# A change to a kernel

A Trainium2 kernel in Tile for eight cores. Each change is traced through the code before it is run; then its result is given, and at the end why.

## The inputs

From the reference program:

~~~python
kernel_name = 'mk_metaformer_d1_conv_nhwc384_1a5eb8'
_drawn_inputs = setup_float32
def setup_float32(seed: int = 0):
    np.random.seed(seed)
    _w = jnp.asarray
    def _rec_inputs():
        import jax
        import jax.numpy as jnp
        _gk = jax.random.key(0)
        x = -0.0005963 + 1.001 * jax.random.normal(jax.random.fold_in(_gk, 1), (8, 32, 32, 384), jnp.float32)
        return x
    x = _rec_inputs()
    def _L0_conv_setup():
        import jax, jax.numpy as jnp
        import numpy as np
        B, H, W, DIM = (8, 32, 32, 384)
        HEAD_DIM = 32
        NUM_HEADS = DIM // HEAD_DIM
        ATTN_DIM = NUM_HEADS * HEAD_DIM
        GP_NUM = 20
        key = jax.random.key(0)
        k1, k2, k3, k4 = jax.random.split(key, 4)
        x = jax.random.normal(k1, (B, H, W, DIM), dtype=jnp.float32)
        W_qkv = jax.random.normal(k2, (DIM, 3 * ATTN_DIM), dtype=jnp.float32) * DIM ** (-0.5)
        gp_w = jax.random.normal(k3, (GP_NUM, DIM), dtype=jnp.float32) * DIM ** (-0.5)
        t_param = jnp.ones((1,), dtype=jnp.float32)
        W_proj = jax.random.normal(k4, (ATTN_DIM, DIM), dtype=jnp.float32) * ATTN_DIM ** (-0.5)
        return {'x': x, 'W_qkv': W_qkv, 'gp_w': gp_w, 't_param': t_param, 'W_proj': W_proj}
    _L0_conv_all = _L0_conv_setup()
    _L0_conv_in = {k: v for k, v in _L0_conv_all.items() if k in ('W_qkv', 'gp_w', 't_param', 'W_proj', )}
    del _L0_conv_all
    def _L0_ffn_setup():
        import jax, jax.numpy as jnp
        import numpy as np
        D_MODEL = 384
        D_FF = 1536
        key = jax.random.key(0)
        k_x, k1, k2, k3, k4 = jax.random.split(key, 5)
        std = 0.02
        return {'x': jax.random.normal(k_x, (16, 2048, D_MODEL), dtype=jnp.float32), 'c_fc_1': std * jax.random.normal(k1, (1536, 32), dtype=jnp.float32), 'c_fc_2': std * jax.random.normal(k2, (1, 12), dtype=jnp.float32), 'c_proj_1': std * jax.random.normal(k3, (32, 1536), dtype=jnp.float32), 'c_proj_2': std * jax.random.normal(k4, (12, 1), dtype=jnp.float32)}
    _L0_ffn_all = _L0_ffn_setup()
    _L0_ffn_in = {k: v for k, v in _L0_ffn_all.items() if k in ('c_fc_1', 'c_fc_2', 'c_proj_1', 'c_proj_2', )}
    del _L0_ffn_all
    return {
        "x": x,
        "L0_conv_W_qkv": _L0_conv_in["W_qkv"],
        "L0_conv_gp_w": _L0_conv_in["gp_w"],
        "L0_conv_t_param": _L0_conv_in["t_param"],
        "L0_conv_W_proj": _L0_conv_in["W_proj"],
        "L0_ffn_c_fc_1": _L0_ffn_in["c_fc_1"],
        "L0_ffn_c_fc_2": _L0_ffn_in["c_fc_2"],
        "L0_ffn_c_proj_1": _L0_ffn_in["c_proj_1"],
        "L0_ffn_c_proj_2": _L0_ffn_in["c_proj_2"],
    }
def setup_float32(seed=0):
    import zlib
    import numpy as np
    out = dict(_drawn_inputs(seed))
    spreads = {}
    factors = {'L0_conv_gp_w': 8.0,
     'L0_ffn_c_fc_1': 8.0,
     'L0_ffn_c_fc_2': 8.0,
     'L0_ffn_c_proj_1': 8.0,
     'L0_ffn_c_proj_2': 8.0}
    for name, (base, spread) in spreads.items():
        noise = np.random.default_rng([zlib.crc32(name.encode()), seed]).standard_normal(out[name].shape)
        drawn = base * np.exp(spread * noise) if base else spread * noise
        out[name] = jnp.asarray(drawn.astype(out[name].dtype))
    for name, factor in factors.items():
        out[name] = (out[name] * factor).astype(out[name].dtype)
    return out
def setup_inputs():
    return {k: jnp.asarray(v).astype(jnp.bfloat16) for k, v in setup_float32(0).items()}
~~~

## The kernel

This version passes the check below.

~~~python
from concourse import bass, mybir
from concourse.masks import make_identity
from concourse.replica_groups import get_cc_xor_peer_info
BF = mybir.dt.bfloat16
F32 = mybir.dt.float32
AF = mybir.ActivationFunctionType
ALU = mybir.AluOpType
AX = mybir.AxisListType
NH = 12
NT = 8
GP = 20
SCALE = 32.0 ** -0.5
LEAD0 = 12
LEAD = 16
RAMP = (1, 9, 17, 25)
EARLY = 8
SEQ = [0, 2, 1, 3, 4, 6, 5, 7, 8, 10, 9, 11]
NDUP = 5
NWARM = 20
NKEEP = 128
PERM = [0, 2, 4, 6, 1, 3, 5, 7]
CHUNKS = [[0], [1], [2, 3], [4, 5], [6, 7]]
def input_shard_spec():
    return {"x": (("core_a", "core_b", "hbm"), None, None, None)}
def kernel(tc, ins, outs):
    nc = tc.nc
    x = ins["x"]
    out = outs[0]
    with tc.sbuf_pool(name="sb", bufs=1) as sb, tc.psum_pool(name="ps", bufs=2) as ps, \
            tc.sbuf_pool(name="wk", bufs=2) as wk:
        epool_cm = tc.sbuf_pool(name="ep", bufs=1)
        ep = epool_cm.__enter__()
        def pst(tag, dt=F32):
            n = 1024 if tag == "g" else 512
            return ps.tile([128, n if dt == F32 else 2 * n], dt, name="ps_" + tag, tag=tag,
                           bufs={"s": 3, "g": 2, "z": 1}[tag])
        xsb = sb.tile([128, NT, 416], BF, name="xsb")
        xv = x[0].rearrange("h w c -> (h w) c").rearrange("(t p) c -> p t c", p=128)
        tp = sb.tile([128, 1], BF, name="tp")
        wx = sb.tile([128, 3, 1184], BF, name="wx")
        gpin = sb.tile([GP, NH, 32], BF, name="gpin")
        wpx = sb.tile([128, 4, 416], BF, name="wpx")
        wpn = sb.tile([128, 3, 416], BF, name="wpn")
        f1 = sb.tile([128, 12, 32], BF, name="f1")
        p1 = sb.tile([32, 1536], BF, name="p1")
        c2 = sb.tile([32, 12], BF, name="c2")
        c2p = sb.tile([128, 12], BF, name="c2p")
        ms = tc.manual_schedule()
        ms.__enter__()
        nc.sync.dma_start(out=xsb[:, 0:2, 0:384], in_=xv[:, 0:2, :])
        nc.scalar.dma_start(out=xsb[:, 2:4, 0:384], in_=xv[:, 2:4, :])
        nc.sync.dma_start(out=xsb[:, 4:6, 0:384], in_=xv[:, 4:6, :])
        nc.scalar.dma_start(out=xsb[:, 6:8, 0:384], in_=xv[:, 6:8, :])
        nc.gpsimd.dma_start(out=tp[:], in_=ins["L0_conv_t_param"][:].unsqueeze(0).broadcast_to([128, 1]))
        nc.scalar.dma_start(out=gpin[:], in_=ins["L0_conv_gp_w"][:, :].flatten().rearrange("(h g d) -> g h d", h=NH, g=GP))
        nc.scalar.dma_start(out=c2[:], in_=ins["L0_ffn_c_fc_2"][:, :].broadcast_to([32, 12]))
        nc.sync.dma_start(out=wx[:, :, 0:1152], in_=ins["L0_conv_W_qkv"].rearrange("(k p) c -> p k c", p=128))
        nc.sync.dma_start(out=c2p[:], in_=ins["L0_ffn_c_proj_2"].rearrange("e o -> o e").broadcast_to([128, 12]))
        nc.sync.dma_start(out=wpn[:, :, 0:384], in_=ins["L0_conv_W_proj"].rearrange("(k p) c -> p k c", p=128))
        def late_loads():
            for q in range(4):
                nc.sync.dma_start(out=wpx[32 * q:32 * q + 32, :, 0:384],
                                  in_=ins["L0_conv_W_proj"][256:384, :].rearrange("(h d) c -> d h c", d=32))
            nc.sync.dma_start(out=f1[:], in_=ins["L0_ffn_c_fc_1"].rearrange("(i p) j -> p i j", p=128))
            nc.sync.dma_start(out=p1[:], in_=ins["L0_ffn_c_proj_1"][:, :])
        ident = sb.tile([128, 128], BF, name="ident")
        make_identity(nc, ident[:])
        mhalf = sb.tile([128, 4], F32, name="mhalf")
        nc.gpsimd.memset(mhalf[:], -0.5)
        mone = sb.tile([128, 4], F32, name="mone")
        nc.gpsimd.memset(mone[:], -1.0)
        ones = sb.tile([128, 32], BF, name="ones")
        nc.vector.memset(ones[:], 1.0)
        bd = sb.tile([128, 3, 4, GP], BF, name="bd")
        nc.vector.memset(bd[:], 0.0)
        gwt = sb.tile([128, NT, NH, 32], BF, name="gwt")
        nc.gpsimd.memset(gwt[:, :, :, GP:32], 0.0)
        gwzt = ep.tile([128, 2, 2, NT, 64], BF, name="gwzt")
        nc.vector.memset(gwzt[:], 0.0)
        epst = sb.tile([128, 1], F32, name="epst")
        nc.vector.memset(epst[:], 1e-6)
        tf = sb.tile([128, 4], F32, name="tf")
        rt = sb.tile([128, 1], F32, name="rt")
        dummy = sb.tile([128, 1], F32, name="dummy")
        nc.scalar.activation(tf[:, 0:1], tp[:], AF.Abs)
        nc.scalar.activation(tf[:, 1:2], tf[:, 0:1], AF.Exp, scale=-1.0)
        nc.scalar.activation(tf[:, 1:2], tf[:, 1:2], AF.Ln, bias=1.0)
        nc.scalar.activation(tf[:, 2:3], tp[:], AF.Relu)
        wz = ep.tile([128, 512], BF, name="wz")
        nc.vector.memset(wz[:], 0.0)
        pw = pst("g")
        def warm(n):
            for i in range(n):
                nc.tensor.matmul(pw[:, 0:512], lhsT=wz[:, 0:128], rhs=wz[:], start=True, stop=True)
        warm(NWARM)
        def warm_z(n):
            p = pst("z")
            for i in range(n):
                nc.tensor.matmul(p[:], lhsT=wz[:, 0:128], rhs=wz[:], start=True, stop=True)
        K1 = sb.tile([32, 32, 12], BF, name="K1")
        K2 = sb.tile([128, 32, 12], BF, name="K2")
        cs = sb.tile([32, 1], F32, name="cs")
        BDP = {}
        def make_bd(part):
            if part == 0:
                pg = BDP["p"] = pst("z", BF)
                for Q in range(3):
                    nc.tensor.transpose(pg[:, Q * 32:Q * 32 + GP],
                                        gpin[:, 4 * Q:4 * Q + 4, :].rearrange("g h d -> g (h d)"), ident[0:GP, 0:GP])
                return
            pg = BDP["p"]
            for j in range(4):
                r = slice(32 * j, 32 * j + 32)
                nc.vector.tensor_copy(bd[r, :, j, :], pg[r, 0:96].rearrange("p (q g) -> p q g", q=3)[:, :, 0:GP])
        def make_k():
            nc.vector.reduce_sum(cs[:], c2[:], axis=AX.X)
            nc.vector.tensor_scalar(cs[:], cs[:], 1.0 / 384.0, None, ALU.mult)
            nc.vector.tensor_scalar(K1[:], K1[:], cs[:], None, ALU.subtract)
        def make_m():
            pm = pst("z", BF)
            for kc in range(3):
                nc.tensor.transpose(pm[:, kc * 32:kc * 32 + 32],
                                    K1[:].rearrange("p j e -> p (j e)")[:, kc * 128:kc * 128 + 128], ident[0:32, 0:32])
            nc.vector.tensor_copy(wx[:, :, 1152:1184], pm[:, 0:96].rearrange("p (k j) -> p k j", k=3))
        mv = sb.tile([128, NT, 2], F32, name="mv")
        rstd = sb.tile([128, NT], F32, name="rstd")
        std = sb.tile([128, NT], F32, name="std")
        xh = sb.tile([128, NT, 384], BF, name="xh")
        xT = sb.tile([128, 3, 1024], BF, name="xT")
        pT = [pst("s", BF) for _ in range(3)]
        def l_stats(t):
            st = wk.tile([128, 6], F32, name="st", bufs=8)
            nc.vector.bn_stats(st[:], xsb[:, t, 0:384])
            return st
        def l_norm(t):
            nc.vector.tensor_scalar(xh[:, t, :], xsb[:, t, 0:384], mv[:, t, 0:1], rstd[:, t:t + 1], ALU.subtract, ALU.mult)
            for kc in range(3):
                nc.tensor.transpose(pT[kc][:, t * 128:(t + 1) * 128], xh[:, t, kc * 128:(kc + 1) * 128], ident[:])
        def l_rstd(a):
            nc.gpsimd.tensor_scalar(rstd[:, a], mv[:, a, 1], 1e-6, None, ALU.add)
            nc.gpsimd.tensor_tensor(rstd[:, a], rstd[:, a], mhalf[:, 0:4], ALU.pow)
        make_bd(0)
        sts = [l_stats(t) for t in range(4)]
        for t in range(4):
            nc.vector.bn_aggr(mv[:, t, :], sts[t][:])
        l_rstd(slice(0, 4))
        sts = [l_stats(t) for t in range(4, 8)]
        for t in range(4):
            nc.vector.bn_aggr(mv[:, 4 + t, :], sts[t][:])
        l_rstd(slice(4, 8))
        nc.gpsimd.affine_select(out=K1[:], in_=c2[:].unsqueeze(1).to_broadcast([32, 32, 12]), pattern=[[-1, 32], [0, 12]],
                                compare_op=ALU.is_equal, fill=0.0, base=0, channel_multiplier=1)
        for t in range(4):
            l_norm(t)
        make_bd(1)
        for t in range(4, 8):
            l_norm(t)
        warm(5)
        nc.scalar.activation(dummy[:], tf[:, 2:3], AF.Exp, scale=-1.0)
        nc.vector.tensor_copy(xT[:, 0, :], pT[0][:])
        nc.scalar.copy(xT[:, 1, :], pT[1][:])
        nc.vector.tensor_copy(xT[:, 2, :], pT[2][:])
        qkT = sb.tile([128, 3328], F32, name="qkT", tag="big", bufs=1)
        qkv_ = qkT[:].bitcast(BF)[:, 0:6144].rearrange("p (q w n) -> p q w n", q=3, w=2)
        qkR = ep.tile([128, 3, 2, 1024], BF, name="qkR")
        def rot_qk(Q):
            for a, b in ((0, 64), (64, 0)):
                nc.sync.dma_start(out=qkR[a:a + 64, Q, :, :], in_=qkv_[b:b + 64, Q, :, :])
        def qk_half(Q, w, half, tag, eng, p=None, po=0):
            if p is None:
                p = pst(tag)
            for kc in range(3):
                nc.tensor.matmul(p[:, po:po + 512], lhsT=wx[:, kc, w * 384 + Q * 128:w * 384 + Q * 128 + 128],
                                 rhs=xT[:, kc, half * 512:half * 512 + 512], start=(kc == 0), stop=(kc == 2))
            d = qkv_[:, Q, w, half * 512:half * 512 + 512]
            if eng == "a":
                nc.scalar.copy(d, p[:, po:po + 512])
            elif eng == "v":
                nc.vector.tensor_copy(d, p[:, po:po + 512])
        def qk_chunk(Q, w, c8):
            p = pst("s")
            for kc in range(3):
                nc.tensor.matmul(p[:, 0:128], lhsT=wx[:, kc, w * 384 + Q * 128:w * 384 + Q * 128 + 128],
                                 rhs=xT[:, kc, c8 * 128:c8 * 128 + 128], start=(kc == 0), stop=(kc == 2))
            nc.scalar.copy(qkv_[:, Q, w, c8 * 128:c8 * 128 + 128], p[:, 0:128])
        E = {}
        Z = {}
        GT = {}
        GZ = {}
        D = {}
        PVP = {}
        VV = {}
        nrm = sb.tile([128, 2, NH * NT], F32, name="nrm")
        rz = nrm[:, 0, :].rearrange("p (h t) -> p h t", h=NH)
        gwT = sb.tile([128, 3, 1024], BF, name="gwT")
        gwR = ep.tile([128, 3, 1024], BF, name="gwR")
        vsb = sb.tile([128, NT, 384], BF, name="vsb")
        outT = sb.tile([128, NH, 256], BF, name="outT")
        def s_half(h, mt, half):
            Q, j = divmod(SEQ[h], 4)
            src = qkv_
            if half == 0:
                E[h, mt] = ep.tile([128, 1024], BF, name="E", tag="E", bufs=29)
            elif h > 0 or mt >= NDUP:
                j = (j + 2) % 4
                src = qkR
            r = slice(32 * j, 32 * j + 32)
            p = pst("s")
            nc.tensor.matmul(p[:], lhsT=src[r, Q, 1, mt * 128:mt * 128 + 128],
                             rhs=src[r, Q, 0, half * 512:half * 512 + 512], start=True, stop=True)
            nc.scalar.activation(E[h, mt][:, half * 512:half * 512 + 512], p[:], AF.Exp, scale=SCALE)
        ZP = {}
        def zp_bank(w):
            if w not in ZP:
                ZP[w] = pst("z")
            return ZP[w]
        FRESH = {}
        def fresh(w):
            f = FRESH.setdefault(w, True)
            FRESH[w] = False
            return f
        def keep_warm(w, n):
            st = FRESH.get(w, True)
            nc.tensor.matmul(zp_bank(w)[:, 0:n], lhsT=wz[:, 0:128], rhs=wz[:, 0:n], start=st, stop=True,
                             skip_group_check=True)
        def z_part(h, mt):
            z = zp_bank(h - 2)
            st = fresh(h - 2)
            for nt in range(NT):
                nc.tensor.matmul(z[:, 256 + nt * 32:288 + nt * 32], lhsT=E[h, mt][:, nt * 128:nt * 128 + 128], rhs=ones[:],
                                 start=(st and nt == 0), stop=(mt == NT - 1), skip_group_check=True)
        def gz_buf(h):
            return gwzt[:, SEQ[h] % 2, (h // 4 * 2 + h % 2) % 2]
        def z_rec(h):
            nc.vector.reciprocal(rz[:, h, :], zp_bank(h - 2)[:, 256:512].rearrange("p (t c) -> p t c", c=32)[:, :, 0])
            o = 32 * (SEQ[h] % 2)
            nc.gpsimd.tensor_tensor(gz_buf(h)[:, :, o:o + GP], gwt[:, :, SEQ[h], 0:GP],
                                    rz[:, h, :].unsqueeze(2).to_broadcast([128, NT, GP]), ALU.mult)
        def z_tr(h, eng="a"):
            p = pst("s", BF)
            hi = SEQ[h] % 4 // 2
            for u in range(4):
                for half in range(2):
                    r = 64 * ((hi + half) % 2)
                    nc.tensor.transpose(p[r:r + 64, u * 128:u * 128 + 128], gz_buf(h)[:, 4 * half + u, :], ident[:],
                                        tile_position=(0, r))
            GT[h] = ep.tile([128, 512], BF, name="gzT", bufs=2)
            if eng == "a":
                nc.scalar.copy(GT[h][:], p[:, 0:512])
            else:
                nc.vector.tensor_copy(GT[h][:], p[:, 0:512])
        def g_half(h, mt, half):
            Q, j = divmod(SEQ[h], 4)
            src = gwT
            if half == 0:
                GZ[h, mt] = pst("g")
            else:
                j = (j + 2) % 4
                src = gwR
            r = slice(32 * j, 32 * j + 32)
            nc.tensor.matmul(GZ[h, mt][:, half * 512:half * 512 + 512], lhsT=src[r, Q, mt * 128:mt * 128 + 128],
                             rhs=GT[h][r, :], start=True, stop=True)
        def ttr(h, mt):
            if mt == 0:
                D[h] = wk.tile([128, NT], F32, name="D", bufs=3)
            e = E[h, mt]
            nc.vector.tensor_tensor_reduce(out=e[:], in0=GZ[h, mt][:], in1=e[:], scale=1.0, scalar=1e-8, op0=ALU.mult,
                                           op1=ALU.add, accum_out=D[h][:, mt:mt + 1])
        def vprep(h, a, b):
            rd = wk.tile([128, NT], F32, name="rd", bufs=3)
            n = b - a
            nc.gpsimd.tensor_tensor(rd[:, 0:n], D[h][:, a:b], mone[:, 0:n], ALU.pow)
            vv = wk.tile([128, 4, 32], BF, name="vv", bufs=3)
            nc.gpsimd.tensor_tensor(vv[:, 0:n, :], vsb[:, a:b, 32 * SEQ[h]:32 * SEQ[h] + 32],
                                    rd[:, 0:n].unsqueeze(2).to_broadcast([128, n, 32]), ALU.mult)
            for m in range(a, b):
                VV[h, m] = vv[:, m - a, :]
        def pv(h, mt):
            z = zp_bank(h)
            st = fresh(h)
            for q in range(4):
                nc.tensor.matmul(z[32 * q:32 * q + 32, 0:256], lhsT=VV[h, mt],
                                 rhs=E[h, mt][:, q * 256:q * 256 + 256], start=st, stop=(mt == NT - 1),
                                 tile_position=(0, 32 * q), skip_group_check=True)
        def pv_evac(h):
            nc.scalar.copy(outT[:, SEQ[h], :], zp_bank(h)[:, 0:256])
        LGE = {}
        def lg_part(Q, half, p=None, po=0, part=3):
            if p is None:
                p = pst("s")
            for u in range(4 if part & 1 else 0):
                t = 4 * half + u
                nc.tensor.matmul(p[:, po + u * 80:po + u * 80 + 80], lhsT=qkv_[:, Q, 0, t * 128:t * 128 + 128],
                                 rhs=bd[:, Q, :, :].rearrange("p j g -> p (j g)"), start=True, stop=True,
                                 skip_group_check=True)
            if not part & 2:
                return
            lg = wk.tile([128, 16, GP], BF, name="lge")
            nc.scalar.activation(lg[:].rearrange("p a g -> p (a g)"), p[:, po:po + 320], AF.Exp, scale=rt[:])
            LGE[Q, half] = lg
        gsum = nrm[:, 1, :].rearrange("p (q f a) -> p q f a", q=3, f=2)
        def lg_norm(Q, half):
            lg = LGE[Q, half]
            s = gsum[:, Q, half, :]
            nc.vector.reduce_sum(s, lg[:], axis=AX.X)
            nc.vector.reciprocal(s, s)
            nc.gpsimd.tensor_tensor(gwt[:, 4 * half:4 * half + 4, 4 * Q:4 * Q + 4, 0:GP],
                                    lg[:].rearrange("p (t j) g -> p t j g", t=4),
                                    s.rearrange("p (t j) -> p t j", t=4).unsqueeze(3).to_broadcast([128, 4, 4, GP]), ALU.mult)
        def lg_tr(Q, eng):
            p = pst("s", BF)
            for t in range(NT):
                nc.tensor.transpose(p[:, t * 128:t * 128 + 128],
                                    gwt[:, t, 4 * Q:4 * Q + 4, :].rearrange("p j g -> p (j g)"), ident[:])
            if eng == "a":
                nc.scalar.copy(gwT[:, Q, :], p[:])
            else:
                nc.vector.tensor_copy(gwT[:, Q, :], p[:])
            for a, b in ((0, 64), (64, 0)):
                nc.sync.dma_start(out=gwR[a:a + 64, Q, :], in_=gwT[b:b + 64, Q, :])
        nc.vector.tensor_tensor(tf[:, 1:2], tf[:, 1:2], tf[:, 2:3], ALU.add)
        nc.vector.reciprocal(rt[:], tf[:, 1:2])
        nc.vector.scalar_tensor_tensor(std[:], mv[:, :, 1], 1e-6, rstd[:], ALU.add, ALU.mult)
        make_k()
        pq = pst("g")
        pk = pst("g")
        qk_half(0, 0, 0, None, "a", pq, 0)
        qk_half(0, 1, 0, None, "v", pk, 0)
        qk_half(0, 0, 1, None, "a", pq, 512)
        qk_half(0, 1, 1, None, "v", pk, 512)
        rot_qk(0)
        late_loads()
        make_m()
        warm_z(3)
        FV = {}
        def f_v(t):
            u = t % 2
            if u == 0:
                FV["p"] = pst("g")
            p = FV["p"]
            for kc in range(3):
                nc.tensor.matmul(p[:, u * 512:u * 512 + 416], lhsT=xT[:, kc, t * 128:t * 128 + 128],
                                 rhs=wx[:, kc, 768:1184], start=(kc == 0), stop=(kc == 2))
            if u == 1:
                pv3 = p[:].rearrange("p (u c) -> p u c", u=2)
                nc.vector.tensor_copy(vsb[:, t - 1:t + 1, :], pv3[:, :, 0:384])
                for v in range(2):
                    nc.vector.tensor_scalar(xsb[:, t - 1 + v, 384:416], pv3[:, v, 384:416], std[:, t - 1 + v:t + v], None,
                                            ALU.mult)
        def f_lg():
            p = pst("g")
            for part in (1, 2):
                for half in range(2):
                    lg_part(0, half, p, 512 * half, part)
        def f_qk(Q, w, half):
            if half == 0:
                FV["qk"] = pst("g")
            p = FV["qk"]
            qk_half(Q, w, half, None, None, p, 512 * half)
            if half == 1:
                nc.vector.tensor_copy(qkv_[:, Q, w, :], p[:])
        fill = {0: [(f_v, 0)], 1: [(f_v, 1)], 2: [(f_lg,)], 3: [(f_v, 2), (lg_norm, 0, 0)], 4: [(f_v, 3), (lg_norm, 0, 1)],
                5: [(f_qk, 1, 0, 0)], 6: [(f_qk, 1, 0, 1), (lg_tr, 0, "v")], 7: [(f_v, 4)], 8: [(f_v, 5)],
                9: [(z_rec, 0), (f_qk, 1, 1, 0)], 10: [(z_tr, 0, "v"), (f_qk, 1, 1, 1), (rot_qk, 1), (f_v, 6)], 11: [(f_v, 7)]}
        for e in range(LEAD0):
            s_half(*divmod(e, NT), 0)
            s_half(*divmod(e, NT), 1)
            if e >= 2 and e - 2 < NT:
                z_part(0, e - 2)
            for f, *ar in fill.get(e, []):
                f(*ar)
        f1T = sb.tile([64, 6, 128], BF, name="f1T")
        p1T = sb.tile([128, 12, 32], BF, name="p1T")
        WPT = wk.tile([128, 3, 384], BF, name="wpT", bufs=1)
        def x_f1():
            p = pst("s", BF)
            for k in range(6):
                nc.tensor.transpose(p[0:64, k * 128:k * 128 + 128], f1[:, 2 * k:2 * k + 2, :].rearrange("p i j -> p (i j)"),
                                    ident[:])
            nc.scalar.copy(f1T[:].rearrange("p k i -> p (k i)"), p[0:64, 0:768])
        def x_p1():
            p = pst("s", BF)
            for i in range(12):
                nc.tensor.transpose(p[:, i * 32:i * 32 + 32], p1[:, i * 128:i * 128 + 128], ident[0:32, 0:32])
            nc.scalar.copy(p1T[:].rearrange("p i j -> p (i j)"), p[:, 0:384])
        def x_wpt(kc):
            p = pst("s", BF)
            for Q in range(3):
                nc.tensor.transpose(p[:, Q * 128:Q * 128 + 128], wpn[:, Q, kc * 128:kc * 128 + 128], ident[:])
            nc.scalar.copy(WPT[:, kc, :], p[:, 0:384])
        def x_wpm():
            p = pst("s")
            for Q in range(2):
                for kc in range(3):
                    nc.tensor.matmul(p[:, Q * 32:Q * 32 + 32], lhsT=WPT[:, kc, 128 * Q:128 * Q + 128], rhs=wx[:, kc, 1152:1184],
                                     start=(Q == 0 and kc == 0), stop=(kc == 2), skip_group_check=True)
            for h in range(4):
                for kc in range(3):
                    for q in range(4):
                        nc.tensor.matmul(p[32 * q:32 * q + 32, 64 + h * 32:96 + h * 32],
                                         lhsT=WPT[:, kc, 256 + 32 * h:288 + 32 * h], rhs=wx[:, kc, 1152:1184],
                                         start=False, stop=(kc == 2), tile_position=(0, 32 * q), skip_group_check=True)
            nc.scalar.copy(wpn[:, 0:2, 384:416], p[:, 0:64].rearrange("p (h j) -> p h j", h=2))
            nc.scalar.copy(wpx[:, :, 384:416], p[:, 64:192].rearrange("p (h j) -> p h j", h=4))
        def x_k2():
            for r in range(4):
                rr = slice(32 * r, 32 * r + 32)
                nc.gpsimd.affine_select(out=K2[rr], in_=c2p[rr].unsqueeze(1).to_broadcast([32, 32, 12]),
                                        pattern=[[-1, 32], [0, 12]], compare_op=ALU.is_equal, fill=0.0, base=0,
                                        channel_multiplier=1)
        t32 = {}
        def x_gelu_table():
            nc.scalar.activation(dummy[:], tf[:, 2:3], AF.Gelu)
        outN = sb.tile([128, 2, 4, 256], BF, name="outN")
        PA = {}
        def x_nat(h):
            Q, j = divmod(SEQ[h], 4)
            for q in range(4):
                nc.sync.dma_start(out=outN[32 * j:32 * j + 32, Q, q, :], in_=outT[32 * q:32 * q + 32, SEQ[h], :])
        def x_proj(t):
            if not t32:
                t32["t"] = sb.tile([128, 3328], F32, name="t32", tag="big", bufs=1)
            p = pst("s")
            for Q in range(2):
                nc.tensor.matmul(p[:, 0:416], lhsT=outN[:, Q, t // 2, (t % 2) * 128:(t % 2) * 128 + 128],
                                 rhs=wpn[:, Q, :], start=(Q == 0), stop=False, skip_group_check=True)
            nc.tensor.matmul(p[:, 0:416], lhsT=ident[:], rhs=xsb[:, t, :], start=False, stop=True, skip_group_check=True)
            nc.scalar.copy(t32["t"][:, t * 416:t * 416 + 416], p[:, 0:416])
        okb = sb.tile([128, 2, 2 * NH * NT], BF, name="okb")
        fsum = sb.tile([1, 1], F32, name="fsum")
        flag = sb.tile([1, 1], mybir.dt.int32, name="flag")
        COND = {}
        def x_range():
            n = nrm[:].rearrange("p a b -> p (a b)")
            nc.gpsimd.tensor_scalar(okb[:, 0, :], n, 2.0 ** -60, None, ALU.is_ge)
            nc.gpsimd.tensor_scalar(okb[:, 1, :], n, 2.0 ** 60, None, ALU.is_le)
            nc.gpsimd.tensor_tensor(okb[:, 0, :], okb[:, 0, :], okb[:, 1, :], ALU.mult)
        def x_flag():
            p = pst("s")
            nc.tensor.matmul(p[0:1, 0:2 * NH * NT], lhsT=ones[:, 0:1], rhs=okb[:, 0, :], start=True, stop=True)
            nc.vector.reduce_sum(fsum[:], p[0:1, 0:2 * NH * NT], axis=AX.X)
            nc.vector.tensor_scalar(flag[:], fsum[:], 128.0 * 2 * NH * NT - 0.5, None, ALU.is_lt)
        def x_cond():
            COND["v"] = nc.values_load(flag[0:1, 0:1],
                                       skip_runtime_bounds_check_because="only a branch condition, never an address")
        extras = {}
        def add(s, f, *a):
            extras.setdefault(s, []).append((f, a))
        for w in range(2):
            for c8 in range(8):
                add(24 + 8 * w + c8, qk_chunk, 2, w, c8)
        add(17, lg_part, 1, 0)
        add(19, lg_part, 1, 1)
        add(20, lg_norm, 1, 0)
        add(21, lg_norm, 1, 1)
        add(24, lg_tr, 1, "v")
        add(39, rot_qk, 2)
        add(41, lg_part, 2, 0)
        add(43, lg_part, 2, 1)
        add(44, lg_norm, 2, 0)
        add(45, lg_norm, 2, 1)
        add(49, lg_tr, 2, "v")
        add(47, x_k2)
        add(52, x_f1)
        add(54, x_p1)
        add(57, x_wpt, 0)
        add(59, x_wpt, 1)
        add(61, x_wpt, 2)
        add(65, x_wpm)
        add(84, x_gelu_table)
        for k in range(4):
            add(88 + 2 * k, x_proj, PERM[k])
        add(86, x_range)
        add(88, x_flag)
        add(91, x_cond)
        NS = NH * NT
        emitted = LEAD0
        hdone = 2 * LEAD0
        zdone = NT - 1
        later = {}
        pvq = {}
        win = {"w": -1, "open": 0, "z": [(1, m) for m in range(NT) if 8 + m > zdone], "p": []}
        def at(s, f, *a):
            later.setdefault(s, []).append((f, a))
        def run(fl):
            for f, a in fl:
                f(*a)
        def window(s, mid):
            w = win["w"]
            if w >= NH or s < win["open"]:
                run(mid)
                return
            zav = [u for u in win["z"] if 8 * u[0] + u[1] <= emitted - 2 or emitted == NS]
            pav = [u for u in win["p"] if pvq.get(u, 1000) <= s]
            rem = len(win["z"]) + len(win["p"])
            left = max(1, 8 * w + 10 - s + 1)
            n = max(2, -(-rem // left)) if w < NH - 1 else 4
            if w < 0:
                n = 3
            first, second = (zav, pav) if len(win["z"]) >= len(win["p"]) else (pav, zav)
            if len(first) < 2 <= len(second):
                first, second = second, first
            take = (first + second)[:n]
            for u in [u for u in take if u in zav]:
                z_part(*u)
                win["z"].remove(u)
            run(mid)
            if take:
                keep_warm(w, NKEEP)
            for u in [u for u in take if u in pav]:
                pv(*u)
                win["p"].remove(u)
            if not win["z"] and not win["p"]:
                if w >= 0:
                    pv_evac(w)
                    if w < 8:
                        at(s + 1, x_nat, w)
                if w + 2 < NH:
                    at(s + 1, z_rec, w + 2)
                    at(s + 2, z_tr, w + 2)
                win["w"] = w = w + 1
                win["open"] = s + 2 if w < NH - 1 else s + 1
                win["z"] = [(w + 2, m) for m in range(NT)] if w + 2 < NH else []
                win["p"] = [(w, m) for m in range(NT)] if w < NH else []
        if True:
            for s in range(NS + 6):
                if s >= NS and win["w"] >= NH:
                    break
                want = min(2 * NS, 2 * (LEAD0 + s + 1) + sum(s >= r for r in RAMP))
                es = list(range(hdone, want))
                hdone = max(hdone, want)
                emitted = hdone // 2
                ev = later.pop(s, [])
                if s < NS:
                    h, mt = divmod(s, NT)
                    for half in range(2):
                        g_half(h, mt, half)
                for e in es:
                    s_half(*divmod(e // 2, NT), e % 2)
                run([x for x in ev if x[0] is z_rec])
                run([x for x in ev if x[0] is z_tr])
                if s < NS:
                    ttr(h, mt)
                    if mt % 2 == 1:
                        vprep(h, mt - 1, mt + 1)
                        for m in (mt - 1, mt):
                            pvq[h, m] = s + (3 if s < NS - 3 else 2)
                window(s, [x for x in ev if x[0] not in (z_rec, z_tr)] + extras.pop(s, []))
        assert not later and not extras, (later, extras)
        epool_cm.__exit__(None, None, None)
        tl = tc.sbuf_pool(name="tl", bufs=1)
        tl_ = tl.__enter__()
        def slow_head(sp, h, oner, gws, gp0):
            r = slice(0, 32)
            r1 = slice(0, 1)
            wst = sp.tile([128, 3, 2, 32], BF, name="wst")
            for w in range(2):
                nc.sync.dma_start(out=wst[:, :, w, :], in_=wx[:, :, bass.ds(h * 32 + w * 384, 32)])
            vst = sp.tile([128, NT, 32], BF, name="vst")
            nc.sync.dma_start(out=vst[:], in_=vsb[:, :, bass.ds(h * 32, 32)])
            gph = sp.tile([32, GP], BF, name="gph")
            nc.sync.dma_start(out=gph[:], in_=gp0[:, bass.ds(h * GP, GP)])
            sqk = sp.tile([32, 2, 1024], BF, name="sqk")
            for w in range(2):
                for half in range(2):
                    p = pst("s")
                    for kc in range(3):
                        nc.tensor.matmul(p[0:32, :], lhsT=wst[:, kc, w, :], rhs=xT[:, kc, half * 512:half * 512 + 512],
                                         start=(kc == 0), stop=(kc == 2))
                    nc.scalar.copy(sqk[:, w, half * 512:half * 512 + 512], p[0:32, :])
            mx = sp.tile([128, NT], F32, name="mx")
            mxb = sp.tile([128, NT], BF, name="mxb")
            for t in range(NT):
                p = pst("g")
                for half in range(2):
                    nc.tensor.matmul(p[:, half * 512:half * 512 + 512], lhsT=sqk[r, 0, t * 128:t * 128 + 128],
                                     rhs=sqk[r, 1, half * 512:half * 512 + 512], start=True, stop=True)
                nc.vector.reduce_max(mx[:, t:t + 1], p[:], axis=AX.X)
            nc.vector.tensor_scalar(mxb[:], mx[:], -1.0, None, ALU.mult)
            p = pst("s", BF)
            for t in range(NT):
                nc.tensor.transpose(p[0:1, t * 128:t * 128 + 128], mxb[:, t:t + 1], ident[:])
            row = sp.tile([1, 1024], BF, name="row")
            nc.scalar.copy(row[:], p[0:1, :])
            e = sp.tile([128, NT, 1024], BF, name="es")
            for mt in range(NT):
                for half in range(2):
                    hs = slice(half * 512, half * 512 + 512)
                    p = pst("s")
                    nc.tensor.matmul(p[:], lhsT=sqk[r, 1, mt * 128:mt * 128 + 128], rhs=sqk[r, 0, hs], start=True, stop=False)
                    nc.tensor.matmul(p[:], lhsT=oner[r1, :], rhs=row[r1, hs], start=False, stop=True)
                    nc.scalar.activation(e[:, mt, hs], p[:], AF.Exp, scale=SCALE)
            z = pst("z")
            for mt in range(NT):
                for nt in range(NT):
                    nc.tensor.matmul(z[:, nt * 32:nt * 32 + 32], lhsT=e[:, mt, nt * 128:nt * 128 + 128], rhs=ones[:],
                                     start=(mt == 0 and nt == 0), stop=(mt == NT - 1), skip_group_check=True)
            rzs = sp.tile([128, NT], F32, name="rzs")
            nc.vector.reciprocal(rzs[:], z[:, 0:256].rearrange("p (t c) -> p t c", c=32)[:, :, 0])
            p = pst("s")
            for t in range(NT):
                nc.tensor.matmul(p[:, t * GP:t * GP + GP], lhsT=sqk[:, 0, t * 128:t * 128 + 128], rhs=gph[:],
                                 start=(t == 0), stop=True, skip_group_check=True)
            pg = p[:, 0:NT * GP].rearrange("p (t g) -> p t g", t=NT)
            mg = sp.tile([128, 2, NT], F32, name="mg")
            lgs = sp.tile([128, NT, GP], F32, name="lgs")
            nc.vector.reduce_max(mg[:, 0, :], pg, axis=AX.X)
            nc.vector.tensor_tensor(lgs[:], pg, mg[:, 0, :].unsqueeze(2).to_broadcast([128, NT, GP]), ALU.subtract)
            nc.scalar.activation(lgs[:], lgs[:], AF.Exp, scale=rt[:])
            nc.vector.reduce_sum(mg[:, 1, :], lgs[:], axis=AX.X)
            nc.vector.reciprocal(mg[:, 1, :], mg[:, 1, :])
            nc.vector.tensor_tensor(gws[:, 0, :, 0:GP], lgs[:], mg[:, 1, :].unsqueeze(2).to_broadcast([128, NT, GP]), ALU.mult)
            nc.vector.tensor_tensor(gws[:, 1, :, 0:GP], gws[:, 0, :, 0:GP], rzs[:].unsqueeze(2).to_broadcast([128, NT, GP]),
                                    ALU.mult)
            gT = sp.tile([32, 2, 1024], BF, name="gT")
            for w in range(2):
                p = pst("s", BF)
                for t in range(NT):
                    nc.tensor.transpose(p[0:32, t * 128:t * 128 + 128], gws[:, w, t, :], ident[:])
                nc.scalar.copy(gT[:, w, :], p[0:32, :])
            d = sp.tile([128, 2, NT], F32, name="ds")
            for mt in range(NT):
                p = pst("g")
                for half in range(2):
                    nc.tensor.matmul(p[:, half * 512:half * 512 + 512], lhsT=gT[:, 0, mt * 128:mt * 128 + 128],
                                     rhs=gT[:, 1, half * 512:half * 512 + 512], start=True, stop=True)
                nc.vector.tensor_tensor_reduce(out=e[:, mt, :], in0=p[:], in1=e[:, mt, :], scale=1.0, scalar=1e-8,
                                               op0=ALU.mult, op1=ALU.add, accum_out=d[:, 0, mt:mt + 1])
            nc.vector.reciprocal(d[:, 1, :], d[:, 0, :])
            vs = sp.tile([128, NT, 32], BF, name="vs")
            nc.vector.tensor_tensor(vs[:], vst[:], d[:, 1, :].unsqueeze(2).to_broadcast([128, NT, 32]),
                                    ALU.mult)
            z = pst("z")
            for mt in range(NT):
                for q in range(4):
                    nc.tensor.matmul(z[32 * q:32 * q + 32, 0:256], lhsT=vs[:, mt, :], rhs=e[:, mt, q * 256:q * 256 + 256],
                                     start=(mt == 0), stop=(mt == NT - 1), tile_position=(0, 32 * q), skip_group_check=True)
            nc.scalar.copy(outT[:, bass.ds(h, 1), :].rearrange("p a n -> p (a n)"), z[:, 0:256])
        with tc.If(COND["v"] != 0):
            with tc.sbuf_pool(name="slow", bufs=1) as sp:
                oner = sp.tile([1, 128], BF, name="oner")
                nc.vector.memset(oner[:], 1.0)
                gws = sp.tile([128, 2, NT, 32], BF, name="gws")
                nc.vector.memset(gws[:], 0.0)
                gp0 = sp.tile([32, NH * GP], BF, name="gp0")
                for j in range(4):
                    nc.sync.dma_start(out=gp0[:].rearrange("p (q j g) -> p q j g", q=3, j=4)[:, :, j, :],
                                      in_=bd[32 * j:32 * j + 32, :, j, :])
                with tc.For_i(0, NH, 1) as h:
                    slow_head(sp, h, oner, gws, gp0)
                for h in range(8):
                    x_nat(h)
                for k in range(4):
                    x_proj(PERM[k])
                x_gelu_table()
        tt = t32["t"]
        mv2 = sb.tile([128, NT, 2], F32, name="mv2")
        rs2 = sb.tile([128, NT], F32, name="rs2")
        yb = sb.tile([128, NT, 2, 32], BF, name="yb")
        yT = sb.tile([64, 1024], BF, name="yT")
        zT = sb.tile([128, 1024], BF, name="zT")
        osb = xh
        outg = tl_.tile([128, 8, NT, 384], BF, name="outg")
        PP = {}
        def t_proj(ks, banks, part=3):
            if ks[0] >= 4 and part & 1:
                for k, bk in zip(ks, banks):
                    t = PERM[k]
                    nc.tensor.matmul(bk, lhsT=ident[:], rhs=xsb[:, t, :], start=True, stop=False, skip_group_check=True)
                    for Q in range(2):
                        nc.tensor.matmul(bk, lhsT=outN[:, Q, t // 2, (t % 2) * 128:(t % 2) * 128 + 128],
                                         rhs=wpn[:, Q, :], start=False, stop=False, skip_group_check=True)
            for h in range(EARLY, NH) if part & 2 else ():
                for k, bk in zip(ks, banks):
                    t = PERM[k]
                    q = t // 2
                    nc.tensor.matmul(bk, lhsT=outT[32 * q:32 * q + 32, SEQ[h], (t % 2) * 128:(t % 2) * 128 + 128],
                                     rhs=wpx[32 * q:32 * q + 32, SEQ[h] - 8, :], start=(h == EARLY and ks[0] < 4),
                                     stop=(h == NH - 1), skip_group_check=True)
            for k, bk in zip(ks, banks):
                PP[k] = bk
        def tvw(k):
            t = PERM[k]
            return tt[:, t * 416:t * 416 + 416]
        def t_add(k):
            if k < 4:
                nc.vector.tensor_tensor(tvw(k), PP[k], tvw(k), ALU.add)
            else:
                nc.scalar.copy(tvw(k), PP[k])
        def t_bn(k):
            st = wk.tile([128, 6], F32, name="st", bufs=8)
            nc.vector.bn_stats(st[:], tvw(k)[:, 0:384])
            nc.vector.bn_aggr(mv2[:, k, :], st[:])
        def t_stat(ks):
            for k in ks:
                t_bn(k)
            a = slice(ks[0], ks[-1] + 1)
            nc.gpsimd.tensor_scalar(rs2[:, a], mv2[:, a, 1], 1e-5, None, ALU.add)
            nc.gpsimd.tensor_tensor(rs2[:, a], rs2[:, a], mhalf[:, 0:len(ks)], ALU.pow)
        I32 = mybir.dt.int32
        nw = sb.tile([128, 3, NT], F32, name="nw")
        def t_rsqrt(a, b):
            v, hv, t, y = nw[:, 0, a:b], nw[:, 1, a:b], nw[:, 2, a:b], rs2[:, a:b]
            nc.vector.tensor_scalar(v, mv2[:, a:b, 1], 1e-5, None, ALU.add)
            nc.vector.tensor_scalar(hv, v, -0.5, None, ALU.mult)
            nc.vector.tensor_scalar(y.bitcast(I32), v.bitcast(I32), 1, None, ALU.logical_shift_right)
            nc.vector.tensor_scalar(y.bitcast(I32), y.bitcast(I32), -1, 0x5F3759DF, ALU.mult, ALU.add)
            for _ in range(3):
                nc.vector.tensor_tensor(t, y, y, ALU.mult)
                nc.vector.tensor_tensor(t, t, hv, ALU.mult)
                nc.vector.scalar_tensor_tensor(y, t, 1.5, y, ALU.add, ALU.mult)
        PY = {}
        def t_ya(ks):
            py = PY[ks[0]] = pst("s", BF)
            for i, k in enumerate(ks):
                nc.vector.tensor_scalar(yb[:, k, :, :], tvw(k)[:, 384:416].unsqueeze(1).to_broadcast([128, 2, 32]),
                                        rs2[:, k:k + 1], None, ALU.mult)
                nc.tensor.transpose(py[0:64, i * 128:i * 128 + 128], yb[:, k, :, :].rearrange("p r j -> p (r j)"), ident[:])
        def t_yb(ks):
            n = len(ks) * 128
            nc.vector.tensor_copy(yT[:, ks[0] * 128:ks[0] * 128 + n], PY[ks[0]][0:64, 0:n])
        FP = {}
        def f_first(ks, u):
            n = len(ks) * 128
            cc_ = slice(ks[0] * 128, ks[0] * 128 + n)
            nb = 3 if len(ks) == 1 else 2
            p = pst("g")
            for b in range(nb):
                for r in range(2):
                    nc.tensor.matmul(p[:, r * 512 + b * n:r * 512 + b * n + n],
                                     lhsT=f1T[32 * r:32 * r + 32, nb * u + b, :], rhs=yT[32 * r:32 * r + 32, cc_],
                                     start=True, stop=True, skip_group_check=True)
            hT = wk.tile([128, 2, 512], BF, name="hT", bufs=3)
            nc.scalar.activation(hT[:, :, 0:nb * n], p[:].rearrange("p (r x) -> p r x", r=2)[:, :, 0:nb * n], AF.Gelu)
            FP[ks[0], u] = hT
        def f_second(ks, u):
            n = len(ks) * 128
            nb = 3 if len(ks) == 1 else 2
            hT = FP.pop((ks[0], u))
            if u == 0:
                FP[ks[0]] = pst("s")
            pz = FP[ks[0]]
            for b in range(nb):
                for r in range(2):
                    cnt = 2 * (nb * u + b) + r
                    w = cnt % 4
                    nc.tensor.matmul(pz[32 * w:32 * w + 32, 0:n], lhsT=p1T[:, cnt, :],
                                     rhs=hT[:, r, b * n:b * n + n], start=(cnt < 4), stop=(cnt >= 8),
                                     tile_position=(0, 32 * w), skip_group_check=True)
        def f_out(ks, tag=None):
            n = len(ks) * 128
            nc.vector.tensor_copy(zT[:, ks[0] * 128:ks[0] * 128 + n], FP[ks[0]][:, 0:n])
            for k in ks:
                po = pst(tag or ("z" if k % 2 else "s"))
                nc.tensor.matmul(po[:, 0:384], lhsT=zT[:, k * 128:k * 128 + 128], rhs=K2[:].rearrange("p j e -> p (j e)"),
                                 start=True, stop=True)
                nc.vector.tensor_tensor(osb[:, k, :], po[:, 0:384], tvw(k)[:, 0:384], ALU.add)
        C0, C1, C2, C3, C4 = CHUNKS
        pa, pb = pst("g"), pst("g")
        t_proj((0, 1, 2, 3), [pa[:, 0:416], pa[:, 512:928], pb[:, 0:416], pb[:, 512:928]])
        t_proj((4, 5), [pst("s")[:, 0:416], pst("s")[:, 0:416]])
        t_add(0)
        t_stat([0])
        t_add(1)
        t_stat([1])
        t_add(4)
        t_add(5)
        t_ya(C0)
        t_add(2)
        t_yb(C0)
        f_first(C0, 0)
        t_stat([2])
        t_ya(C1)
        t_add(3)
        f_first(C0, 1)
        t_yb(C1)
        t_stat([3])
        f_second(C0, 0)
        f_first(C1, 0)
        f_second(C0, 1)
        t_bn(4)
        f_out(C0)
        f_first(C1, 1)
        b67 = [pst("z")[:, 0:416], pst("s")[:, 0:416]]
        t_proj((6, 7), b67, 1)
        t_ya(C2)
        t_yb(C2)
        t_bn(5)
        f_first(C2, 0)
        f_second(C1, 0)
        f_second(C1, 1)
        t_proj((6, 7), b67, 2)
        t_rsqrt(4, 6)
        f_out(C1, "s")
        t_add(6)
        t_add(7)
        t_ya(C3)
        f_first(C2, 1)
        t_yb(C3)
        f_second(C2, 0)
        t_bn(6)
        t_bn(7)
        f_first(C2, 2)
        f_second(C2, 1)
        f_first(C3, 0)
        f_second(C2, 2)
        f_out(C2)
        t_rsqrt(6, 8)
        f_first(C3, 1)
        f_second(C3, 0)
        t_ya(C4)
        t_yb(C4)
        f_first(C3, 2)
        f_second(C3, 1)
        f_first(C4, 0)
        f_second(C3, 2)
        f_out(C3)
        f_first(C4, 1)
        f_second(C4, 0)
        f_first(C4, 2)
        f_second(C4, 1)
        f_second(C4, 2)
        f_out(C4)
        ms.__exit__(None, None, None)
        ov = out.rearrange("b h w c -> b (h w) c").rearrange("b (q two p) c -> b p two q c", p=128, two=2)
        with tc.collective(replica_groups=[list(range(8))], shared_outs=[outg[:]], sems=NT) as cc:
            for arm in tc.SwitchCoreId([mybir.EngineType.Pool, mybir.EngineType.SP]):
                rank = arm.logical % 8
                if rank == 0:
                    cc.wait_entry_barrier(synchronizes=[])
                    for k in range(NT):
                        inc = 0
                        for r in range(1, 8):
                            me = get_cc_xor_peer_info(arm.logical ^ r, r, node_id_4=arm.node_id_4)
                            inc += bin(me.peer_dma_mask).count("1")
                        for ko in ([0, 1] if k == 0 else [k + 1] if k < NT - 1 else []):
                            nc.sync.dma_start(out=ov[0, :, ko // 4, ko % 4, :], in_=osb[:, ko, :])
                        cc.wait_inc(cc.sems[k], inc, acquire=[outg[:, r, k, :] for r in range(1, 8)])
                        nc.sync.dma_start(out=ov[1:8, :, k // 4, k % 4, :].rearrange("b p c -> p b c"), in_=outg[:, 1:8, k, :])
                else:
                    peer = get_cc_xor_peer_info(arm.logical, rank, node_id_4=arm.node_id_4)
                    for k in range(NT):
                        cc.remote_dma(outg[:, rank, k, :], osb[:, k, :], remote_sem=cc.sems[k], pid=peer.peer_pid,
                                      routing_id=peer.peer_routing_id, dma_engine_mask=peer.peer_dma_mask)
        tl.__exit__(None, None, None)
~~~

## The check

Each version is built for the chip and then run in the instruction-level simulator with its race detector on. The run must end, and the outputs must be finite and agree with the reference within bounds. A version can fail by a data race, a semaphore race, a deadlock, NaN or inf, wrong values, a read of memory that it has not written, or a refusal by the build. The simulator fills memory that was never written with NaN and refuses most reads of bytes that still belong to an earlier tile. Tile gives a tile its slot at its first write; tiles of one tag take their slots in the order in which the code first writes them, while other ready work may be reordered; a deadlock over slots is found when the kernel is built.

## Change 1, to the kernel above

~~~diff
--- before.py
+++ after.py
@@ -507,6 +507,9 @@
             run(mid)
             if take:
                 keep_warm(w, NKEEP)
+            if s == NS - 1 + 2:
+                for _ in range(8):
+                    keep_warm(w, 256)
             for u in [u for u in take if u in pav]:
                 pv(*u)
                 win["p"].remove(u)
@@ -700,15 +703,18 @@
         I32 = mybir.dt.int32
         nw = sb.tile([128, 3, NT], F32, name="nw")
         def t_rsqrt(a, b):
-            v, hv, t, y = nw[:, 0, a:b], nw[:, 1, a:b], nw[:, 2, a:b], rs2[:, a:b]
+            v, hv, y = nw[:, 0, a:b], nw[:, 1, a:b], rs2[:, a:b]
             nc.vector.tensor_scalar(v, mv2[:, a:b, 1], 1e-5, None, ALU.add)
             nc.vector.tensor_scalar(hv, v, -0.5, None, ALU.mult)
             nc.vector.tensor_scalar(y.bitcast(I32), v.bitcast(I32), 1, None, ALU.logical_shift_right)
             nc.vector.tensor_scalar(y.bitcast(I32), y.bitcast(I32), -1, 0x5F3759DF, ALU.mult, ALU.add)
             for _ in range(3):
-                nc.vector.tensor_tensor(t, y, y, ALU.mult)
-                nc.vector.tensor_tensor(t, t, hv, ALU.mult)
-                nc.vector.scalar_tensor_tensor(y, t, 1.5, y, ALU.add, ALU.mult)
+                for k in range(a, b):
+                    nc.vector.scalar_tensor_tensor(nw[:, 2, k:k + 1], rs2[:, k:k + 1], nw[:, 1, k:k + 1], rs2[:, k:k + 1],
+                                                   ALU.mult, ALU.mult)
+                for k in range(a, b):
+                    nc.vector.scalar_tensor_tensor(rs2[:, k:k + 1], nw[:, 2, k:k + 1], 1.5, rs2[:, k:k + 1],
+                                                   ALU.add, ALU.mult)
         PY = {}
         def t_ya(ks):
             py = PY[ks[0]] = pst("s", BF)
@@ -739,6 +745,7 @@
             hT = FP.pop((ks[0], u))
             if u == 0:
                 FP[ks[0]] = pst("s")
+                nc.tensor.matmul(FP[ks[0]][:, 0:512], lhsT=wz[:, 0:128], rhs=wz[:, 0:512], start=True, stop=True)
             pz = FP[ks[0]]
             for b in range(nb):
                 for r in range(2):
@@ -781,34 +788,34 @@
         t_bn(4)
         f_out(C0)
         f_first(C1, 1)
+        t_ya(C2)
+        t_bn(5)
+        t_yb(C2)
+        f_second(C1, 0)
+        f_first(C2, 0)
+        t_rsqrt(4, 6)
+        f_second(C1, 1)
         b67 = [pst("z")[:, 0:416], pst("s")[:, 0:416]]
         t_proj((6, 7), b67, 1)
-        t_ya(C2)
-        t_yb(C2)
-        t_bn(5)
-        f_first(C2, 0)
-        f_second(C1, 0)
-        f_second(C1, 1)
+        f_first(C2, 1)
         t_proj((6, 7), b67, 2)
-        t_rsqrt(4, 6)
         f_out(C1, "s")
+        t_ya(C3)
+        t_yb(C3)
         t_add(6)
         t_add(7)
-        t_ya(C3)
-        f_first(C2, 1)
-        t_yb(C3)
         f_second(C2, 0)
+        f_first(C2, 2)
+        f_second(C2, 1)
         t_bn(6)
         t_bn(7)
-        f_first(C2, 2)
-        f_second(C2, 1)
         f_first(C3, 0)
         f_second(C2, 2)
         f_out(C2)
         t_rsqrt(6, 8)
+        t_ya(C4)
         f_first(C3, 1)
         f_second(C3, 0)
-        t_ya(C4)
         t_yb(C4)
         f_first(C3, 2)
         f_second(C3, 1)
~~~

### Trace

1. The hunks, in order.
 - `window`: at `s == NS - 1 + 2`, eight more `keep_warm(w, 256)` write the tag-"z" bank of window `w`, reading `wz`.
 - `t_rsqrt`: the Newton step becomes two `scalar_tensor_tensor` per column, on `nw` rows 1 and 2 and on `rs2`.
 - `f_second`: at `u == 0` a matmul of `wz` by `wz` fills columns 0:512 of the new tag-"s" tile.
 - Tail order: `t_ya`, `t_yb`, `t_bn`, `t_rsqrt`, `f_first`, `f_second` and the `b67` tiles move. Tags s, z, g, `hT` and `st` are involved.

2. Is the window still valid at s = 97? `pvq[h, m] = s + (3 if s < NS - 3 else 2)` gives (11,6) and (11,7) at s = 95 the value 97. Thus `w` is still 11 at 97, and `n` is 4, so both remaining pieces are taken. The eight warm matmuls come before these `pv` calls. `FRESH[11]` is False because earlier pieces, such as (11,4) at 95, called `fresh(11)`. They therefore run with `start=False` and zero operands.

3. Could those eight destroy the sum? The first `pv` of window 11 wrote columns 0:256 in all four quadrants with `start=True`, or followed a `keep_warm` that did not call `fresh`. The Trainium skill's PSUM page says a matmul without the first flag adds where the bit is set. Zero times zero adds 0 to columns 0:256. The remaining `pv` use `start=st`, which is False, and add the last two products. `pv_evac(11)` follows on ScalarE with a tile dependency. At this point `wz` is still inside pool `ep`, since `epool_cm.__exit__` comes after the loop.

4. Arithmetic of `t_rsqrt`. Old: t = y·y·hv, then y = (t + 1.5)·y. New: t = (y·hv)·y, with `nw[:, 1, k:k + 1]` as the [128,1] scalar, then the same update. `hv` is written from `v` before the loop. All operands are fp32 SBUF starting at partition 0, so no second-quadrant input arises. For (4, 6), columns 4 and 5 are covered; for (6, 8), columns 6 and 7. The values agree apart from rounding order.

5. Are statistics ready in the new order? `t_ya(C2)` reads `rs2` columns 2 and 3, written by `t_stat([2])` and `t_stat([3])`. `t_rsqrt(4, 6)` follows `t_bn(4)` and `t_bn(5)`. `t_ya(C3)` follows that rsqrt. `t_bn(6)` and `t_bn(7)` follow `t_add(6)` and `t_add(7)`. `t_ya(C4)` now stands directly after `t_rsqrt(6, 8)`. Each producer precedes its reader.

6. Can tag "s", three slots, form a cycle? First writes in order: k4, k5, py0, py1, FP0, po0, py2, FP1, bank k7, po1, py3, FP2, po2, py4, FP3, po4.
 - py2 needs py1, read by `t_yb(C1)` earlier.
 - FP1 needs FP0, copied in `f_out(C0)` earlier.
 - Bank k7 needs po0, consumed in `f_out(C0)`.
 - po1 needs py2, read by `t_yb(C2)`.
 - py3 needs FP1, copied at the start of `f_out(C1, "s")`.
 - FP2 needs bank k7, copied by `t_add(7)`, which is written before `f_second(C2, 0)`.
 - po2 needs po1; py4 needs py3, read by `t_yb(C3)`; FP3 needs FP2, copied in `f_out(C2)`.
 Every release is written before the write that needs it.

7. Tags "z", "g" and `hT`. The `z` bank of k6 is freed by `t_add(6)`, before `f_out(C2)` writes po3. `g` alternates two slots: `pa` is freed by `t_add(0)` and `t_add(1)`, written before `f_first(C0, 0)`, `pb` by `t_add(2)` and `t_add(3)`, written before `f_first(C0, 1)`, and each `f_first` tile by its own Gelu, written directly after its matmuls. `hT` has three slots: (C2,0) needs (C0,1), already used by `f_second(C0, 1)`; (C2,1) needs (C1,0), used; (C2,2) needs (C1,1), used; (C3,0) needs (C2,0), used by `f_second(C2, 0)`. No later-written use is required.

8. Does the new matmul in `f_second` spoil the second FFN product? It writes zeros to the full 2 KiB bank with `start=True`. The four `cnt < 4` matmuls then start again in quadrants 0 to 3 and overwrite columns 0:n. Both are TensorE writes, and the column-tile starts follow the full-array matmul in queue order. If its operand is finite its product is simply discarded; the columns past n are never read by `f_out`.

9. Who owns `wz` at that point? Its definition is `wz = ep.tile([128, 512], BF, name="wz")`. The only write is `nc.vector.memset(wz[:], 0.0)`. The pool ends with `epool_cm.__exit__(None, None, None)`, before any `f_second` call. In the previous version every `wz` reader (`warm`, `warm_z`, `keep_warm`) lay before that line. The added line reads `wz[:, 0:128]` and `wz[:, 0:512]` five times after it, once for each chunk.

10. What takes those bytes? After the exit, `tl` opens and declares `outg = tl_.tile([128, 8, NT, 384]...)`, 49152 bytes per partition, and the `slow` pool opens inside `tc.If`. Pool `ep` held 29 × 2048 = 59392 bytes of `E`, 12288 of `qkR`, 6144 of `gwR`, 4096 of `gwzt`, 2048 of `gzT` and 1024 of `wz`, about 83 KiB. `tl` and `slow` are evidently meant for that region. No line keeps `wz` out of it or rewrites the zeros.

11. Could the access be harmless? `outg` is filled only in the final collective, and the slow branch is skipped when the range test holds. The zeros may then physically remain, and releases that count every accessor could order `outg` after these reads. No printed line re-acquires `wz`, however: the reads lie outside the tile's pool lifetime. On the slow branch its bytes could also be given to other tiles.

12. Weighing. The window warmers, the algebra, the statistics order and the slot order all close. The outstanding fault is the use of `wz` after its pool closed, present in every `f_second` with `u == 0`, first at `f_second(C0, 0)`. The expected outcome is a refusal of that read as one of released memory. A builder check or a slot cycle is a less likely form of the same fault. A pass remains possible if the release waits for these late readers.

Verdict before the run: it reads memory that it has not written, or goes out of bounds (chance of passing: 30 in 100).

### Result

The version deadlocked.

~~~text
concourse.bass_interp.DeadlockException: Deadlock detected!
Core 0, ins I-3405, BassTilePoolBoundary (release boundary of pool ep) from kernel.py::553 deadlocked waiting for instruction I-3897, InstMatmult from kernel.py::748 to complete in instruction I-3405
Core 0, ins I-3405, BassTilePoolBoundary (release boundary of pool ep) from kernel.py::553 deadlocked waiting for instruction I-4086, InstMatmult from kernel.py::748 to complete in instruction I-3405
Core 0, ins I-3406, BassTilePoolBoundary (alloc boundary of pool tl) from kernel.py::555 deadlocked waiting for instruction I-3405, BassTilePoolBoundary (release boundary of pool ep) from kernel.py::553 to complete in instruction I-3406
Core 0, ins I-3409, BassTileConditionalBlock from kernel.py::642 deadlocked waiting for instruction I-3405, BassTilePoolBoundary (release boundary of pool ep) from kernel.py::553 to complete in instruction I-3409
Core 0, ins I-3812, InstMatmult from kernel.py::680 deadlocked waiting for instruction I-3748, InstTensorCopy from kernel.py::641 to complete in instruction I-3812
Core 0, ins I-3812, InstMatmult from kernels/tile_own_96af5
~~~

## Trying a fix

Steps 9 to 11 found it: I-3405, the release boundary of `ep`, waits for `wz` readers I-3897 and I-4086 at line 748, while I-3406 and I-3409 wait for I-3405. The repair has to supply a lifetime for `wz` through the tail, hence pool `sb`. The message is cut.

~~~diff
--- before.py
+++ after.py
@@ -87,5 +87,5 @@
         nc.scalar.activation(tf[:, 1:2], tf[:, 1:2], AF.Ln, bias=1.0)
         nc.scalar.activation(tf[:, 2:3], tp[:], AF.Relu)
-        wz = ep.tile([128, 512], BF, name="wz")
+        wz = sb.tile([128, 512], BF, name="wz")
         nc.vector.memset(wz[:], 0.0)
         pw = pst("g")
~~~

With `wz` in `sb`, the release of `ep` no longer depends on tail matmuls. The first peak is unchanged: 1024 bytes leave `ep` and enter `sb`. Later `outg` plus `slow` need about 80000 bytes against 83968 left in `ep`, so they fit. Tags s, z, g and `hT` release each slot before its next writer. A second fault hidden by this deadlock remains the main risk, judged small. Chance of passing: 88 in 100.

The patched version passed the check.

The run confirms that with `wz` in `sb` the build ends and the outputs agree; the patched version was not run on a chip. The patch cures the fault, gives up no line of the change and adds no order. "Steps 9 to 11 found it" is too strong: they found the late reads, but no step closed the ring. No run tested a hunk of the change alone.

## Why change 1 failed

The rule, shown by the message, is that a pool's release boundary waits for every reader of its tiles, including readers written later. Before the change every reader of `wz` stood ahead of `epool_cm.__exit__(None, None, None)`, so the release had nothing to wait for behind it.

The added matmul in `f_second` reads `wz` behind the `If`, and the `If` waits for the release. The ring then has to lead from the `If` back to that matmul. I-3812, an `InstMatmult`, waits for I-3748, an `InstTensorCopy`; counted from the `If` at line 642, line 680 is the `t_proj` matmul that reads `outT`, and line 641 is the copy into `outT` that ends `slow_head`, which is called inside the `If`.

The link from the added matmul back to I-3812 is not printed. Likely it is tensor queue order under `manual_schedule`, and also the slots: with three slots on tag "s", the first `FP` tile takes the slot of the k = 5 `t_proj` bank.

On a chip. The build stops while the instructions are being ordered, so no program exists and nothing reaches a chip.

The trace in hindsight. Step 9 found the right line and step 11 the right mechanism, "releases that count every accessor could order `outg` after these reads", but step 11 offered it as a way for the access to be harmless, and step 12 as a route to a pass. Step 12's expected refusal of a released read, and with it the verdict, was false. So was step 11's remark that the slow branch could give the bytes to other tiles: the release waits for the readers, so no later tile can get those bytes before them.

Step 10 named `tl` and the `If`, but no step asked whether the late readers depend on them. The printed code answers: `tl` and the `If` with pool `slow` come next, `slow_head` writes `outT`, `t_proj` reads `outT`, and `f_second` comes after `t_proj`.

Step 6 listed the "s" order, which already puts the first `FP` tile three places after k5, but checked only releases inside the tail and not the pool boundary. Its list also stops short of the last two "s" tiles, those of `f_second(C4, 0)` and `f_out(C4)`, which close as well. Step 10's placing of `outg` at the opening of `tl` is loose: that tile is declared after the `If`. The patched version passed with the tail order and the window warmers in place, as steps 2, 3, 5, 6 and 7 allow.

To carry over. When a change adds a late reader of an existing tile, find the pool it was taken from and that pool's exit. If the exit stands before the new reader, list what reuses the pool's space and check whether the reader depends on it, because a release that waits for the reader then closes a cycle.
